# VectorE statistics stage of the mixer: an added scaled-variance operation inside the per-half variance step

A Trainium2 kernel in raw Bass, reviewed for correctness before it was run.

## The reference

~~~python
import numpy as np
import jax
import jax.numpy as jnp
def _softmax(x, axis=-1):
    return jax.nn.softmax(x, axis=axis)
def _gelu(x):
    return jax.nn.gelu(x, approximate=True)
def _silu(x):
    return jax.nn.silu(x)
def _sigmoid(x):
    return jax.nn.sigmoid(x)
def _layernorm(x, axis=-1, eps=1e-05):
    m = jnp.mean(x, axis=axis, keepdims=True)
    v = jnp.var(x, axis=axis, keepdims=True)
    return (x - m) / jnp.sqrt(v + eps)
def _scatter_add(tgt, idx, src, axis=0):
    return tgt.at[idx].add(src)
def _segment_sum(src, seg, n):
    return jax.ops.segment_sum(src, seg, n)
kernel_name = 'mk_decoder_preln_d1_seqx_r4_0d55a5'
def setup_inputs(seed: int=0):
    np.random.seed(seed)
    _w = jnp.asarray
    def _rec_inputs():
        import jax
        import jax.numpy as jnp
        _rk = jax.random.key(seed)
        x = 0.0002417 + 0.9998 * jax.random.normal(jax.random.fold_in(_rk, 1), (4, 1024, 256), jnp.float32)
        _lenS = 1024 - jax.random.randint(jax.random.fold_in(_rk, 7), (4,), 0, max(1, 1024 // 4) + 1, jnp.int32)
        _lenS2 = 64 - jax.random.randint(jax.random.fold_in(_rk, 8), (4,), 0, max(1, 64 // 4) + 1, jnp.int32)
        _ctx_1024P = jax.random.normal(jax.random.fold_in(_rk, 11), (4, 16, 256), jnp.float32)
        _ctx_1024c = jax.random.dirichlet(jax.random.fold_in(_rk, 511), 0.3 * jnp.ones((16,), jnp.float32), (4, 64))
        _ctx_1024t = jnp.einsum('bsk,bkd->bsd', _ctx_1024c, _ctx_1024P)
        _ctx_1024t = _ctx_1024t * jax.lax.rsqrt(jnp.mean(jnp.square(_ctx_1024t)) + 1e-12) * 0.953939
        ctx_1024 = 7.22013e-05 + 1.00017 * (_ctx_1024t + 0.3 * jax.random.normal(jax.random.fold_in(_rk, 611), (4, 64, 256), jnp.float32))
        return (x, ctx_1024)
    x, ctx_1024 = _rec_inputs()
    def _L0_attn_setup():
        import jax, jax.numpy as jnp
        import numpy as np
        BSZ, T, DM, N = (8, 1024, 256, 64)
        LN_EPS = 1e-05
        key = jax.random.key(seed)
        ks = jax.random.split(key, 7)
        return {'x': jax.random.normal(ks[0], (BSZ, T, DM), jnp.float32), 'log_A': jax.random.normal(ks[1], (DM, N), jnp.float32) * 0.01 - 4.0, 'B_param': jax.random.normal(ks[2], (DM, N), jnp.float32) * 0.01, 'C_param': jax.random.normal(ks[3], (DM, N), jnp.float32) * 0.01, 'D_param': jnp.ones((DM,), jnp.float32), 'log_dt': jax.random.normal(ks[4], (DM,), jnp.float32) * 0.01 - 4.0, 'ln_gamma': jnp.ones((DM,), jnp.float32), 'ln_beta': jnp.zeros((DM,), jnp.float32), 'W_out': jax.random.normal(ks[5], (DM, DM), jnp.float32) / np.sqrt(DM).astype(np.float32), 'b_out': jnp.zeros((DM,), jnp.float32)}
    _L0_attn_all = _L0_attn_setup()
    _L0_attn_in = {k: v for k, v in _L0_attn_all.items() if k in ('log_A', 'B_param', 'C_param', 'D_param', 'log_dt', 'ln_gamma', 'ln_beta', 'W_out', 'b_out')}
    del _L0_attn_all
    def _L0_xattn_setup():
        import jax, jax.numpy as jnp
        import numpy as np
        N, S, E, H = (4, 512, 256, 16)
        D = E // H
        key = jax.random.key(seed)
        k1, k2, k3, k4 = jax.random.split(key, 4)
        return {'values': jax.random.normal(k1, (N, S, E), dtype=jnp.float32), 'keys': jax.random.normal(k2, (N, S, E), dtype=jnp.float32), 'query': jax.random.normal(k3, (N, S, E), dtype=jnp.float32), 'W_out': jax.random.normal(k4, (E, E), dtype=jnp.float32) * (1.0 / np.sqrt(E)), 'b_out': jnp.zeros((E,), dtype=jnp.float32)}
    _L0_xattn_all = _L0_xattn_setup()
    _L0_xattn_in = {k: v for k, v in _L0_xattn_all.items() if k in ('W_out', 'b_out')}
    del _L0_xattn_all
    def _L0_ffn_setup():
        import jax, jax.numpy as jnp
        import numpy as np
        D_IN, D_HID = (256, 1024)
        def _ternary(key, shape):
            return jax.random.randint(key, shape, -1, 2).astype(jnp.float32)
        def _tlin(x, w, s):
            return jnp.einsum('bsi,oi->bso', x, w) * s
        key = jax.random.key(seed)
        ks = jax.random.split(key, 12)
        inv = lambda fan: 1.0 / np.sqrt(fan).astype(np.float32)
        return {'x': jax.random.normal(ks[0], (4, 512, D_IN), dtype=jnp.float32), 'w1_w': _ternary(ks[1], (D_HID, D_IN)), 'w1_s': jax.random.uniform(ks[2], (D_HID,), dtype=jnp.float32) * inv(D_IN), 'w2_w': _ternary(ks[3], (D_HID, D_IN)), 'w2_s': jax.random.uniform(ks[4], (D_HID,), dtype=jnp.float32) * inv(D_IN), 'h1_w': _ternary(ks[5], (D_HID, D_HID)), 'h1_s': jax.random.uniform(ks[6], (D_HID,), dtype=jnp.float32) * inv(D_HID), 'h2_w': _ternary(ks[7], (D_HID, D_HID)), 'h2_s': jax.random.uniform(ks[8], (D_HID,), dtype=jnp.float32) * inv(D_HID), 'w3_w': _ternary(ks[9], (D_IN, D_HID)), 'w3_s': jax.random.uniform(ks[10], (D_IN,), dtype=jnp.float32) * inv(D_HID)}
    _L0_ffn_all = _L0_ffn_setup()
    _L0_ffn_in = {k: v for k, v in _L0_ffn_all.items() if k in ('w1_w', 'w1_s', 'w2_w', 'w2_s', 'h1_w', 'h1_s', 'h2_w', 'h2_s', 'w3_w', 'w3_s')}
    del _L0_ffn_all
    return {'x': x, 'ctx_1024': ctx_1024, 'L0_attn_log_A': _L0_attn_in['log_A'], 'L0_attn_B_param': _L0_attn_in['B_param'], 'L0_attn_C_param': _L0_attn_in['C_param'], 'L0_attn_D_param': _L0_attn_in['D_param'], 'L0_attn_log_dt': _L0_attn_in['log_dt'], 'L0_attn_ln_gamma': _L0_attn_in['ln_gamma'], 'L0_attn_ln_beta': _L0_attn_in['ln_beta'], 'L0_attn_W_out': _L0_attn_in['W_out'], 'L0_attn_b_out': _L0_attn_in['b_out'], 'L0_xattn_W_out': _L0_xattn_in['W_out'], 'L0_xattn_b_out': _L0_xattn_in['b_out'], 'L0_ffn_w1_w': _L0_ffn_in['w1_w'], 'L0_ffn_w1_s': _L0_ffn_in['w1_s'], 'L0_ffn_w2_w': _L0_ffn_in['w2_w'], 'L0_ffn_w2_s': _L0_ffn_in['w2_s'], 'L0_ffn_h1_w': _L0_ffn_in['h1_w'], 'L0_ffn_h1_s': _L0_ffn_in['h1_s'], 'L0_ffn_h2_w': _L0_ffn_in['h2_w'], 'L0_ffn_h2_s': _L0_ffn_in['h2_s'], 'L0_ffn_w3_w': _L0_ffn_in['w3_w'], 'L0_ffn_w3_s': _L0_ffn_in['w3_s']}
def reference(x, ctx_1024, L0_attn_log_A, L0_attn_B_param, L0_attn_C_param, L0_attn_D_param, L0_attn_log_dt, L0_attn_ln_gamma, L0_attn_ln_beta, L0_attn_W_out, L0_attn_b_out, L0_xattn_W_out, L0_xattn_b_out, L0_ffn_w1_w, L0_ffn_w1_s, L0_ffn_w2_w, L0_ffn_w2_s, L0_ffn_h1_w, L0_ffn_h1_s, L0_ffn_h2_w, L0_ffn_h2_s, L0_ffn_w3_w, L0_ffn_w3_s):
    import jax
    import jax.numpy as jnp
    def _L0_attn_ref(x, log_A, B_param, C_param, D_param, log_dt, ln_gamma, ln_beta, W_out, b_out):
        import jax, jax.numpy as jnp
        import numpy as np
        BSZ, T, DM, N = (8, 1024, 256, 64)
        LN_EPS = 1e-05
        residual = x
        mu = jnp.mean(x, axis=-1, keepdims=True)
        var = jnp.mean(jnp.square(x - mu), axis=-1, keepdims=True)
        xn = (x - mu) / jnp.sqrt(var + LN_EPS) * ln_gamma + ln_beta
        dt = jnp.exp(log_dt)
        dA = jnp.exp(-jnp.exp(log_A) * dt[:, None])
        dB = B_param * dt[:, None]
        def step(h, u):
            h = dA * h + dB * u[..., None]
            y = jnp.einsum('dn,bdn->bd', C_param, h) + D_param * u
            return (h, y)
        h0 = jnp.zeros((x.shape[0], x.shape[2], dA.shape[1]), x.dtype)
        _, ys = jax.lax.scan(step, h0, jnp.swapaxes(xn, 0, 1))
        y = jnp.swapaxes(ys, 0, 1)
        y = jnp.einsum('btd,ed->bte', y, W_out) + b_out
        return residual + y
    def _L0_xattn_ref(values, keys, query, W_out, b_out):
        import jax, jax.numpy as jnp
        import numpy as np
        N, S, E, H = (4, 512, 256, 16)
        D = E // H
        n = query.shape[0]
        v = values.reshape(n, -1, H, D)
        k = keys.reshape(n, -1, H, D)
        q = query.reshape(n, -1, H, D)
        energy = jnp.einsum('nqhd,nkhd->nhqk', q, k)
        attn = jax.nn.softmax(energy / jnp.sqrt(jnp.float32(D)), axis=-1)
        out = jnp.einsum('nhqk,nkhd->nqhd', attn, v).reshape(n, -1, E)
        return out @ W_out.T + b_out
    def _L0_ffn_ref(x, w1_w, w1_s, w2_w, w2_s, h1_w, h1_s, h2_w, h2_s, w3_w, w3_s):
        import jax, jax.numpy as jnp
        import numpy as np
        D_IN, D_HID = (256, 1024)
        def _ternary(key, shape):
            return jax.random.randint(key, shape, -1, 2).astype(jnp.float32)
        def _tlin(x, w, s):
            return jnp.einsum('bsi,oi->bso', x, w) * s
        h = jax.nn.silu(_tlin(x, w1_w, w1_s)) * _tlin(x, w2_w, w2_s)
        h = jax.nn.gelu(_tlin(h, h1_w, h1_s), approximate=False)
        h = jax.nn.gelu(_tlin(h, h2_w, h2_s), approximate=False)
        return _tlin(h, w3_w, w3_s)
    x = x + _L0_attn_ref(_layernorm(x, axis=-1), L0_attn_log_A, L0_attn_B_param, L0_attn_C_param, L0_attn_D_param, L0_attn_log_dt, L0_attn_ln_gamma, L0_attn_ln_beta, L0_attn_W_out, L0_attn_b_out)
    x = x + _L0_xattn_ref(ctx_1024, ctx_1024, _layernorm(x, axis=-1), L0_xattn_W_out, L0_xattn_b_out)
    x = x + _L0_ffn_ref(_layernorm(x, axis=-1), L0_ffn_w1_w, L0_ffn_w1_s, L0_ffn_w2_w, L0_ffn_w2_s, L0_ffn_h1_w, L0_ffn_h1_s, L0_ffn_h2_w, L0_ffn_h2_s, L0_ffn_w3_w, L0_ffn_w3_s)
    return x
_drawn_inputs = setup_inputs
def setup_inputs(seed=0):
    import zlib
    import numpy as np
    out = dict(_drawn_inputs(seed))
    spreads = {'L0_attn_D_param': (1.0, 0.2),
     'L0_attn_ln_gamma': (1.0, 0.2),
     'L0_attn_ln_beta': (0.0, 0.1),
     'L0_attn_b_out': (0.0, 0.1),
     'L0_xattn_b_out': (0.0, 0.1)}
    factors = {}
    for name, (base, spread) in spreads.items():
        noise = np.random.default_rng([zlib.crc32(name.encode()), seed]).standard_normal(out[name].shape)
        drawn = base * np.exp(spread * noise) if base else spread * noise
        out[name] = jnp.asarray(drawn.astype(out[name].dtype))
    for name, factor in factors.items():
        out[name] = (out[name] * factor).astype(out[name].dtype)
    return out
~~~

## The kernel before

This version passed the check below.

Parts that the change does not touch are left out, as marked.

~~~python
import math
import numpy as np
import concourse.bass as bass
from concourse import mybir
from contextlib import ExitStack
F32 = mybir.dt.float32
F32R = mybir.dt.float32r
I32 = mybir.dt.int32
ACT = mybir.ActivationFunctionType
ALU = mybir.AluOpType
AX = mybir.AxisListType
P = 128
BATCH, T, DM = 4, 1024, 256
N = 64
L = 64
CH = T // L
BC = BATCH * CH
TOK = BATCH * T
TILES = TOK // P
KEYS, HEADS, HD = 64, 16, 16
HID = 1024
BLK = 512
NBLK = TOK // BLK
TPB = BLK // P
EPS = 1e-5
DH = DM // P
HC = HID // P
OCT = 8
GRP = 16
NGRP = P // GRP
NOCT = P // OCT
SB = 16
STAGE = {0: 3, 4: 0, 1: 2}
EXP_AT = {0: 1, 1: 2, 2: 4, 3: 5, 4: 3, 5: 6, 6: 7, 7: 8}
LAG = 2
ACT_SHARE = 16
ACT_STATS = (8, 16)
ROWS_AT = 3
PAD = L
PARTS = ((0, 0), (0, 1), (1, 0), (1, 1), (0, 2), (1, 2), (0, 3), (1, 3))
def mixer_parts(nc, ctx, a, t):
# ... lines 42 to 46 left out
    def sem(name):
        return ctx.enter_context(nc.semaphore(name))
    tok = nc.alloc_sbuf_tensor_at("tok", [P, BATCH, P, CH], F32, offset=t["zone_a"])
    GG = nc.alloc_sbuf_tensor_at("GG", [P, P, L], F32, offset=t["zone_a"] + 4 * P * BC)
    GGf = GG[:, :, :].rearrange("p d m -> p (d m)")
    EE = nc.alloc_sbuf_tensor_at("EE", [P, P, N], F32, offset=t["zone_e"])
# ... lines 53 to 58 left out
    stn = sb("stn", [P, TILES, 6], "d")
    mvn = sb("mvn", [P, TILES, 2], "d")
    scan = nc.alloc_sbuf_tensor_at("scan", [P, 2, BLK], F32, offset=t["x1t_at"])
    dec = sb("dec", [P, P, CH], "d")
# ... lines 63 to 72 left out
    spread = sb("spread", [P, 2, BC], "d")
    rs, ng = spread[:, 0, :], spread[:, 1, :]
    svn = sb("svn", [P, TILES], "d")
    rsm = sb("rsm", [P, TILES], "d")
# ... lines 77 to 80 left out
    dtc = sb("dtc", [P, 4], "d")
    tsum = sb("tsum", [P, 2, SB], "d")
    ttw = [nc.alloc_sbuf_tensor_at(f"tt{k}", [P, 2 * GRP * PAD], F32, offset=t[n]) for k, n in enumerate(("w1_at", "w2_at"))]
    TT_AT = [(ring, GRP * PAD * k) for k in range(4)] + [(w, GRP * PAD * k) for w in ttw for k in range(2)]
    TT = [w[:, at:at + GRP * PAD] for w, at in TT_AT]
# ... lines 86 to 147 left out
            e.wait_ge(k_ev, h + 1)
            for v in range(4):
                c = (P * (1 - h) + 32 * v) * PAD
                e.dma_start(kr[0, c:c + 32 * PAD].rearrange("(q m) -> q m", q=4), ksb[v:P:32, h, :]).then_inc(kr_st, 16)
        e.wait_ge(kr_st, 128)
        e.wait_ge(kr_pad, 16)
        for g in range(NGRP):
            if g == 6:
                e.wait_ge(nat_v, 1)
            tt_load(e, g)
            if g in (1, 3, 5):
                entries_load(e, (5, 6, 7)[g // 2])
        e.dma_start(bo[:, :], a["ab"].partition_broadcast(P)).then_inc(wo_in, 16)
        e.dma_start(woT[:, :, :], a["aW"]).then_inc(wo_in, 16)
        for n in ("xW", "keys", "scl"):
            e.dma_start(t[n], a[n]).then_inc(k_in, 16)
    def sync_core(e):
        e.wait_ge(h_ps, NOCT)
        for n in ("w1", "w2", "w3"):
            e.dma_start(t["d" + n], a[n]).then_inc(w_d, 16)
        e.dma_start(t["dh1"], a["h1"]).then_inc(h1_d, 16)
        e.wait_ge(w_d, 48)
        e.wait_ge(w_ps, NOCT)
        for n in ("w1", "w2", "w3"):
            e.dma_start(t[n].bitcast(F32), t["d" + n]).then_inc(w_in, 16)
    def sync_hidden(e):
        e.wait_ge(h1_d, 16)
        e.dma_start(t["h1"].bitcast(F32), t["dh1"]).then_inc(w_in, 16)
        e.dma_start(t["dh2"], a["h2"]).then_inc(h2_d, 16)
    def x1_store(e, i):
        e.wait_ge(x1a, i)
        e.dma_start(x1d[i], xres[:, 4 * i:4 * i + 4, :].rearrange("p j d -> p (j d)")).then_inc(x1_st, 16)
    def mask(e, g):
        e.wait_ge(xr_T_in[g], 48)
        for h in range(2):
            e.wait_ge(t_mask, 2 * g + h)
            v = TT[g][L * h:L * h + L, :].rearrange("p (d t) -> p d t", d=GRP)
            e.affine_select(out=v, in_=v, compare_op=ALU.is_ge, fill=0.0, base=L - 1,
                            pattern=[[0, GRP], [-1, L]], channel_multiplier=-1).then_inc(t_mask, 1)
    def bias(e, tile):
        e.wait_ge(base, tile + 1)
        e.tensor_tensor(xres[:, tile, :], xres[:, tile, :], bo[:, :], ALU.add).then_inc(base_b, 1)
    def gpsimd_prep(e):
        e.memset(ident[:, :], 0.0).then_inc(const, 1)
        e.memset(rev[:, :], 0.0).then_inc(const, 1)
        e.memset(pick[:, :], 0.0).then_inc(const, 1)
        e.memset(mhalf[:, :], -0.5).then_inc(const, 1)
        for h in range(2):
            e.wait_ge(const, 4 + h)
            e.iota(esc[L * h:L * h + L, :], [[0, 1]], base=-L, channel_multiplier=1, allow_small_or_imprecise_dtypes=True).then_inc(const, 1)
        e.wait_ge(const, 6)
        e.memset(pick[:, 3:4], 1.0).then_inc(const, 1)
        e.wait_ge(const, 7)
        e.affine_select(out=ident[:, :], in_=ident[:, :], compare_op=ALU.not_equal, fill=1.0, base=0,
                        pattern=[[-1, P]], channel_multiplier=1).then_inc(const, 1)
        for h in range(2):
            blk = rev[64 * h:64 * h + 64, 64 * h:64 * h + 64]
            e.wait_ge(const, 8 + h)
            e.affine_select(out=blk, in_=blk, compare_op=ALU.not_equal, fill=1.0, base=-63,
                            pattern=[[1, 64]], channel_multiplier=1).then_inc(const, 1)
        e.wait_ge(const, 10)
        e.dma_start(kr[:, DM * PAD:DM * PAD + L], rev[0:1, L:2 * L]).then_inc(kr_pad, 16)
        def power(b):
            here = slice(SB * b, SB * b + SB)
            e.wait_ge(sv_rdy, b + 1)
            e.tensor_tensor(rn[:, 0, here], sv[:, here], mhalf[:, 0:SB], ALU.pow).then_inc(powd, 1)
        e.wait_ge(d_in, 32)
        e.wait_ge(w_row, 2)
        e.wait_ge(g_row, 7)
        for row in (0, N):
            v = GG[row:row + 1, :, L - 1]
            e.tensor_tensor(v, v, edit[row:row + 1, 0, :], ALU.add).then_inc(d_add, 1)
        e.wait_ge(d_add, 2)
        power(0)
        e.wait_ge(k_ps, 1)
        e.wait_ge(powd, 1)
        for row in (0, N):
            e.tensor_copy(GG[row:row + 1, :, L - 1], edit[row:row + 1, 1, :]).then_inc(g_back, 1)
        e.wait_ge(g_back, 2)
        power(1)
        e.wait_ge(nat_v, 1)
        e.wait_ge(powd, 2)
        e.tensor_tensor(rsm[:, :], svn[:, :], mhalf[:, :], ALU.pow).then_inc(natural, 1)
        e.wait_ge(natural, 1)
    def gpsimd_core(e):
        e.wait_ge(z_h, 3)
        for g in range(NGRP):
            mask(e, g)
        e.wait_ge(t_mask, 2 * NGRP)
        e.wait_ge(wo_in, 32)
        for tile in range(TILES):
            bias(e, tile)
    def scalar(e):
        e.wait_ge(coef_in, 32)
        e.activation(dtc[:, 2:4], dtc[:, 0:2], ACT.Exp).then_inc(exps, 1)
        e.activation(natA, natA, ACT.Exp).then_inc(exps, 1)
        e.wait_ge(coef_t, 1)
        e.activation(pk[:, 0, :], alT, ACT.Exp, scale=-1.0).then_inc(pk_done, 1)
        for k in range(1, 6):
            e.activation(pk[:, k, :], alT, ACT.Exp, scale=-float(2 ** k)).then_inc(pk_done, 1)
        e.activation(a64[:, :], alT, ACT.Exp, scale=-float(L)).then_inc(pk_done, 1)
        e.wait_ge(pk_done, 7)
        e.activation(dec[:, :, 1:CH], a64[:, :].unsqueeze(2).to_broadcast([P, P, CH - 1]), ACT.Copy).then_inc(dec_rdy, 1)
        e.wait_ge(g_row, 1)
        for row in (0, N):
            e.activation(edit[row:row + 1, 1, :], GG[row:row + 1, :, L - 1], ACT.Copy).then_inc(w_row, 1)
        def tile_stats(first, until):
            here, n = slice(first, until), until - ACT_STATS[0]
            e.wait_ge(xr_in[first // 4], 16)
            if n > 4:
                e.wait_ge(t_var, n - 4)
            for j in range(first, until):
                e.activation(junk[j % 4], xres[:, j, :], ACT.Copy, accum_out=tsum[:, 0, j:j + 1]).then_inc(t_sum, 1)
            e.wait_ge(t_sum, n)
            e.activation(tsum[:, 1, here], tsum[:, 0, here], ACT.Copy, scale=-1.0 / (16 * DM)).then_inc(t_mean, 1)
            e.activation(mvn[:, here, 0], tsum[:, 0, here], ACT.Copy, scale=1.0 / DM).then_inc(t_mean, 1)
            e.wait_ge(t_mean, n // 2)
            for j in range(first, until):
                e.activation(junk[j % 4], xres[:, j, :], ACT.Square, bias=tsum[:, 1, j:j + 1], scale=1.0 / 16, accum_out=mvn[:, j, 1:2]).then_inc(t_var, 1)
        def row_evac():
            e.wait_ge(k_ps, 1)
            for h in range(2):
                e.activation(ksb[:, h, :], kps[h], ACT.Copy).then_inc(k_ev, 1)
        def norm_apply(b):
            e.wait_ge(spr, 4 * b + 4)
            for c in range(2 * SB * b, 2 * SB * b + ACT_SHARE):
                if c == ROWS_AT:
                    row_evac()
                if c % CH == 0:
                    e.wait_ge(x_in[c // CH], 32)
                v = tok[:, c // CH, :, c % CH]
                e.activation(v, v, ACT.Identity, bias=ng[:, c:c + 1], scale=rs[:, c:c + 1]).then_inc(z_rdy, 1)
        def spread_exp(g):
            e.wait_ge(e_ps, 1)
            e.activation(EE[:, GRP * g:GRP * g + GRP, :].rearrange("p d n -> p (d n)"), pair[STAGE[g]][:, :], ACT.Exp, scale=esc[:, :]).then_inc(e_rdy, 1)
        def entry_exp(g):
            e.wait_ge(E_in[g], 32)
            v = EE[:, GRP * g:GRP * g + GRP, :].rearrange("p d n -> p (d n)")
            e.activation(v, v, ACT.Exp, scale=esc[:, :]).then_inc(e_rdy, 1)
        def residual_base(j):
            e.activation(xres[:, j, :], xres[:, j, :], ACT.Identity, bias=ngn[:, j:j + 1], scale=rsn[:, j:j + 1]).then_inc(base, 1)
        for first in range(*ACT_STATS, 4):
            tile_stats(first, first + 4)
        e.wait_ge(const, 10)
        norm_apply(0)
        norm_apply(1)
        for g in (0, 1, 4):
            spread_exp(g)
        done = 0
        for o in range(NOCT):
            e.wait_ge(y_ps, o + 1)
            e.activation(tok[:, :, OCT * o:OCT * o + OCT, :], yps[o % 4].rearrange("p (i b c) -> p b i c", i=OCT, b=BATCH), ACT.Copy).then_inc(y_out, 1)
            if o % 2 == 0 and o < 10:
                entry_exp((2, 3, 5, 6, 7)[o // 2])
            if o == 2:
                e.wait_ge(natural, 3)
            until = 0 if o < 2 else min(2 * o - 2 + 2 * max(0, o - 7), TILES)
            for j in range(done, until):
                residual_base(j)
            done = until
    def y_evac(e, i):
        e.wait_ge(y_t, i + 1)
        if i >= 4:
            e.wait_ge(pr_ps, i - 3)
        e.activation(yT[i % 4].rearrange("p (h c t) -> p c h t", h=DH, c=8),
                     y_bank(i).rearrange("p (c h t) -> p c h t", c=8, h=DH), ACT.Copy).then_inc(y_tev, 1)
    def vector(e):
        e.memset(dec[:, :, 0], 0.0).then_inc(dec0, 1)
        e.wait_ge(exps, 2)
        for u, h in enumerate((1, 0)):
            e.tensor_scalar(al2[:, u, :], natA[:, h, :], dtc[:, 2 + h:3 + h], None, ALU.mult).then_inc(coef, 1)
        e.tensor_tensor(natB, natB, natC, ALU.mult).then_inc(coef, 1)
        e.wait_ge(coef, 3)
        for u, h in enumerate((1, 0)):
            e.tensor_scalar(w2[:, u, :], natB[:, h, :], dtc[:, 2 + h:3 + h], None, ALU.mult).then_inc(coef, 1)
        e.wait_ge(coef_t, 1)
        e.tensor_copy(GG[:, :, L - 1:L], wT.unsqueeze(2)).then_inc(g_row, 1)
        def double(k):
            n = 2 ** k
            e.wait_ge(pk_done, k + 1)
            e.wait_ge(g_row, k + 1)
            e.tensor_tensor(GG[:, :, L - 2 * n:L - n], GG[:, :, L - n:L], pk[:, k, :].unsqueeze(2).to_broadcast([P, P, n]), ALU.mult).then_inc(g_row, 1)
        def stats(first, until):
            for j in range(first, until):
                if j % 4 == 0:
                    e.wait_ge(xr_in[j // 4], 16)
                e.bn_stats(stn[:, j, :], xres[:, j, :]).then_inc(stat, 1)
                n = j if j < SB else j - (ACT_STATS[1] - ACT_STATS[0])
                if j % SB >= 2:
                    e.wait_ge(stat, n - 1)
                    e.bn_aggr(mvn[:, j - 2, :], stn[:, j - 2, :]).then_inc(aggr, 1)
        def last_two(b):
            until, n = (ACT_STATS[0], TILES)[b], ACT_STATS[0] + SB * b
            for j in (until - 2, until - 1):
                e.wait_ge(stat, n - (until - 1 - j))
                e.bn_aggr(mvn[:, j, :], stn[:, j, :]).then_inc(aggr, 1)
        def variances(b):
            if b == 0:
                e.wait_ge(t_var, ACT_STATS[1] - ACT_STATS[0])
            e.wait_ge(aggr, ACT_STATS[0] + SB * b)
            here = slice(SB * b, SB * b + SB)
            e.tensor_scalar(sv[:, here], mvn[:, here, 1], 1.0 + EPS, EPS * EPS, ALU.mult, ALU.add).then_inc(sv_rdy, 1)
        def spreads(b):
            here = slice(SB * b, SB * b + SB)
            e.wait_ge(powd, b + 1)
            e.scalar_tensor_tensor(rn[:, 1, here], mvn[:, here, 0], -1.0, rn[:, 0, here], ALU.mult, ALU.mult).then_inc(shift, 1)
            e.wait_ge(shift, b + 1)
            for h in range(2):
                for u in range(2):
                    e.tensor_copy(spread[L * h:L * h + L, :, 2 * SB * b + u:2 * SB * (b + 1):2], rn[L * u:L * u + L, :, here]).then_inc(spr, 1)
        def norms(b):
            e.wait_ge(spr, 4 * b + 4)
            for c in range(2 * SB * b + ACT_SHARE, 2 * SB * (b + 1)):
                if c % CH == 0 or c == 2 * SB * b + ACT_SHARE:
                    e.wait_ge(x_in[c // CH], 32)
                v = tok[:, c // CH, :, c % CH]
                e.tensor_scalar(v, v, rs[:, c:c + 1], ng[:, c:c + 1], ALU.mult, ALU.add).then_inc(z_dve, 1)
        def part(b, q):
            return tok[:, 2 * b:2 * b + 2, 32 * q:32 * q + 32, :]
        def gamma(n):
            b, q = PARTS[n]
            e.wait_ge(z_rdy, ACT_SHARE * (b + 1))
            e.wait_ge(z_dve, (2 * SB - ACT_SHARE) * (b + 1))
            e.tensor_tensor(part(b, q), part(b, q), gam[:, 32 * q:32 * q + 32].unsqueeze(1).unsqueeze(3).to_broadcast([P, 2, 32, CH]), ALU.mult).then_inc(z_h, 1)
        def beta(n):
            b, q = PARTS[n]
            e.wait_ge(z_h, n + 1)
            e.tensor_tensor(part(b, q), part(b, q), bet[:, 32 * q:32 * q + 32].unsqueeze(1).unsqueeze(3).to_broadcast([P, 2, 32, CH]), ALU.add).then_inc(z_b, 1)
        for k in range(4):
            double(k)
        stats(0, 4)
        double(4)
        stats(4, ACT_STATS[0])
        last_two(0)
        double(5)
        variances(0)
        stats(SB, SB + 8)
        spreads(0)
        stats(SB + 8, TILES)
        last_two(1)
        variances(1)
        e.tensor_scalar(svn[:, :], mvn[:, :, 1], EPS, None, ALU.add).then_inc(nat_v, 1)
        norms(0)
        spreads(1)
        e.wait_ge(bc_in, 64)
        gamma(0)
        beta(0)
        gamma(1)
        beta(1)
        norms(1)
        gamma(2)
        beta(2)
        e.wait_ge(dec0, 1)
        e.wait_ge(dec_rdy, 1)
        gamma(3)
        for o in range(NOCT):
            decay = dec[:, OCT * o:OCT * o + OCT, :].rearrange("p d c -> p (d c)")
            e.wait_ge(h_ps, o + 1)
            if o >= 2:
                e.wait_ge(y_ps, o - 1)
            for b in range(BATCH):
                seq = slice(OCT * CH * b, OCT * CH * (b + 1))
                ins = e.tensor_tensor_scan(scan[:, o % 2, seq], decay, hps[o % 2][:, seq], 0.0, ALU.mult, ALU.add)
            ins.then_inc(h_scan, 1)
            if o % 2 == 0 and 3 + o // 2 < len(PARTS):
                beta(3 + o // 2)
            elif o % 2 == 1 and 4 + o // 2 < len(PARTS):
                gamma(4 + o // 2)
            if o == 1:
                e.wait_ge(natural, 1)
                e.tensor_scalar(rsn[:, :], rsm[:, :], 1.0, None, ALU.add).then_inc(natural, 1)
                e.scalar_tensor_tensor(ngn[:, :], mvn[:, :, 0], -1.0, rsm[:, :], ALU.mult, ALU.mult).then_inc(natural, 1)
    def x1_add(e, i):
        e.wait_ge(base_b, 4 * i + 4)
        e.wait_ge(pr_ps, i + 1)
        v = xres[:, 4 * i:4 * i + 4, :].rearrange("p j d -> p (j d)")
        e.tensor_tensor(t["x1t"][:, :] if i == 1 else v, p_bank(i)[:, :], v, ALU.add).then_inc(x1a, 1)
    def tensor(e):
        e.wait_ge(const, 10)
        e.wait_ge(coef, 5)
        e.transpose(alT, al2[:, :, :].rearrange("p u n -> p (u n)"), ident[:, :])
        e.transpose(wT, w2[:, :, :].rearrange("p u n -> p (u n)"), ident[:, :]).then_inc(coef_t, 1)
        e.wait_ge(g_row, 7)
        e.wait_ge(d_add, 2)
        e.wait_ge(pk_done, 7)
        e.wait_ge(w_row, 2)
        for v in range(4):
            for q in range(4):
                for h in range(2):
                    c = (v * 32 + q * 8) * L
                    ins = e.matmul(kps[h][32 * q:32 * q + 32, :], pick[N * h:N * h + N, 3 - v:35 - v], GGf[N * h:N * h + N, c:c + 8 * L], start=(v == 0), stop=(v == 3))
        ins.then_inc(k_ps, 1)
        e.wait_ge(t_var, ACT_STATS[1] - ACT_STATS[0])
        for i in range(GRP):
            for g, h, u in ((0, 0, 0), (4, 1, 1), (0, 1, 0), (4, 0, 1), (1, 0, 0), (1, 1, 0)):
                rows, c = slice(N * u, N * u + N), GRP * g + i
                ins = e.matmul(pair[STAGE[g]][L * h:L * h + L, N * i:N * i + N], ident[rows, c:c + 1].to_broadcast([N, L]), al2[rows, 1 - h, :], start=True, stop=True)
        ins.then_inc(e_ps, 1)
        e.wait_ge(k_ev, 2)
        e.wait_ge(dec0, 1)
        e.wait_ge(z_b, 2)
        for k in range(5):
            e.matmul(hps[k % 2].rearrange("p (a d) -> p a d", a=4), ident[:, :], dec[:, :, 0].unsqueeze(1).to_broadcast([P, 4, P]), start=True, stop=True)
        def state(o, c):
            i = OCT * o + c
            for h in range(2):
                rhs = tok[L * h:L * h + L, :, i, 0:CH - 1]
                rows = slice(N * (1 - h), N * (2 - h))
                out = hps[o % 2][rows, :].rearrange("p (b d c) -> p d b c", b=BATCH, d=OCT)[:, c, :, 1:CH]
                ins = e.matmul(out, EE[L * h:L * h + L, i, :], rhs, start=True, stop=True)
            return ins
        def within(o, c):
            i = OCT * o + c
            for h in range(2):
                rows = slice(L * h, L * h + L)
                ins = e.matmul(yps[o % 4][rows, c * BC:(c + 1) * BC].rearrange("p (b c) -> p b c", b=BATCH), TT[o // 2 % 8][rows, (i % GRP) * PAD:(i % GRP) * PAD + L], tok[rows, :, i, :], start=(c == 0), stop=False)
            return ins
        def carried(o, c):
            i = OCT * o + c
            for h in range(2):
                rows, other = slice(L * h, L * h + L), slice(N * (1 - h), N * (2 - h))
                ins = e.matmul(yps[o % 4][rows, c * BC:(c + 1) * BC], GG[other, i, :], scan[other, o % 2, :].rearrange("p (b d c) -> p d b c", b=BATCH, d=OCT)[:, c], start=False, stop=(c == OCT - 1))
            return ins
        e.wait_ge(z_b, 3)
        e.wait_ge(e_rdy, 1)
        for c in range(OCT):
            ins = state(0, c)
        ins.then_inc(h_ps, 1)
        for o in range(NOCT + 1):
            if o < NOCT and o % 2 == 0:
                e.wait_ge(t_mask, o + 2)
            if o + 1 < NOCT and o % 2 == 1:
                e.wait_ge(e_rdy, EXP_AT[o // 2 + 1])
            if o + 1 < NOCT and o % 4 == 3:
                e.wait_ge(z_b, (4, 6, 8)[o // 4])
            if o >= 1:
                e.wait_ge(h_scan, o)
            if o == 0:
                e.wait_ge(e_rdy, EXP_AT[1])
            if o == 1:
                e.wait_ge(g_back, 2)
            if o == 2:
                e.wait_ge(e_rdy, EXP_AT[4])
            if 4 <= o < NOCT:
                e.wait_ge(y_out, o - 3)
            for c in range(OCT + LAG):
                if c < OCT and o + 1 < NOCT:
                    ins = state(o + 1, c)
                    if c == OCT - 1:
                        ins.then_inc(h_ps, 1)
                if c < OCT and o < NOCT:
                    ins = within(o, c)
                    if c == OCT - 1:
                        ins.then_inc(w_ps, 1)
                if c == LAG and o >= 1:
                    e.wait_ge(w_ps, o)
                if c >= LAG and o >= 1:
                    ins = carried(o - 1, c - LAG)
                    if c == OCT + LAG - 1:
                        ins.then_inc(y_ps, 1)
    def y_turn(e, i):
        if i < 2:
            e.wait_ge(y_out, NOCT)
        else:
            e.wait_ge(y_tev, (1, 2, 3, 5, 6, 7)[i - 2])
        bank = y_bank(i)
        for c in range(8):
            ins = e.transpose(bank[:, c * P:(c + 1) * P], tok[:, i // 2, :, 8 * (i % 2) + c], rev[:, :])
        ins.then_inc(y_t, 1)
    def y_project(e, i, tiles=range(TPB)):
        e.wait_ge(y_tev, i + 1)
        if i in (2, 3, 4):
            e.wait_ge(x1a, i - 1)
        elif i in (6, 7):
            e.wait_ge(x1a, i - 2)
        for j in tiles:
            for h in range(DH):
                ins = e.matmul(p_bank(i)[:, j * DM:(j + 1) * DM], yT[i % 4][:, h * BLK + j * P:h * BLK + (j + 1) * P],
                               woT[:, h, :], start=(h == 0), stop=(h == DH - 1))
            if i == 0 and j == 1:
                ins.then_inc(p0_ps, 1)
        if tiles[-1] == TPB - 1:
            ins.then_inc(pr_ps, 1)
    return {"sync_mixer": sync_mixer, "sync_core": sync_core, "sync_hidden": sync_hidden, "gpsimd_prep": gpsimd_prep, "gpsimd_core": gpsimd_core, "scalar": scalar,
            "vector": vector, "tensor": tensor, "x1_store": x1_store, "y_evac": y_evac, "x1_add": x1_add, "y_turn": y_turn, "y_project": y_project,
            "x1_st": x1_st, "x1a": x1a, "w_in": w_in, "k_in": k_in, "w_d": w_d, "h2_d": h2_d, "pr_ps": pr_ps, "p0_ps": p0_ps, "y_tev": y_tev,
            "base_b": base_b, "h_scan": h_scan, "y_out": y_out, "xres": xres, "temps": take["d"]}
def exact_weights_parts(nc, ctx, a, t, out_done):
    def sb(name, shape, dt=F32):
        return ctx.enter_context(nc.sbuf_tensor(name, shape, dt))
    def sem(name):
        return ctx.enter_context(nc.semaphore(name))
    turned = {n: t[n].bitcast(F32) for n in ("w1", "w2", "w3", "h1", "h2")}
    ha = sb("haX", [P, HC, BLK])
    hb = sb("hbX", [P, HC, BLK])
    zT = sb("zTX", [P, DH * BLK])
    xt = sb("xtX", [P, TPB * DM])
    nat = sb("natX", [P, TPB, DM])
    sg = sb("sgX", [P, 2, BLK])
    st = sb("stX", [P, TPB, 6])
    mv = sb("mvX", [P, TPB, 2])
    lnv = sb("lnvX", [P, 3, TPB])
    ve, rs, mh = lnv[:, 0, :], lnv[:, 1, :], lnv[:, 2, :]
    pair, ident, scl = t["pair"], t["ident"], t["scl"]
    h_ps = [pair[k // 2][:, 512 * (k % 2):512 * (k % 2) + 512] for k in range(4)]
# ... lines 553 to 568 left out
    def exact_gpsimd(e, needed):
        with e.If(needed):
# ... lines 571 to 573 left out
            with e.Fori(0, NBLK) as i:
                e.wait_ge(var_rdy, i + 1)
                e.tensor_tensor(rs, ve, mh, ALU.pow).then_inc(rstd, 1)
    def exact_scalar(e, needed):
        with e.If(needed):
# ... lines 579 to 592 left out
    def exact_vector(e, needed):
        with e.If(needed):
            with e.Fori(0, NBLK) as i:
# ... lines 596 to 605 left out
                for m in range(TPB):
                    e.tensor_scalar(nat[:, m, :], xt[:, m * DM:(m + 1) * DM], mv[:, m, 0:1], rs[:, m:m + 1], ALU.subtract, ALU.mult).then_inc(nat_rdy, 1)
                for m in range(HC):
                    e.wait_ge(sg_rdy, 8 * i + (m + 1))
                    e.scalar_tensor_tensor(ha[:, m, :], pair[m % 2][:, 512:1024], sc2[:, m:m + 1], sg[:, m % 2, :], ALU.mult, ALU.mult).then_inc(gate_rdy, 1)
                e.wait_ge(o_t, i + 1)
                e.tensor_tensor(xt[:, :], pair[1][:, :], xt[:, :], ALU.add).then_inc(fin, 1)
# ... lines 613 to 653 left out
def layer_program(nc, ctx, a, t):
# ... lines 655 to 660 left out
    def sem(name):
        return ctx.enter_context(nc.semaphore(name))
# ... lines 663 to 679 left out
    lnv = sb("lnv", [P, 3, TPB], "s")
    ve, rs, mh = lnv[:, 0, :], lnv[:, 1, :], lnv[:, 2, :]
    red = sb("red", [P, 3, 2, 8], "s")
    bits = sb("bits", [P, DM], "s", I32)
# ... lines 684 to 700 left out
    S = {n: sem("f_" + n) for n in names}
    def blk_rows(d, i):
        return d[bass.ds(i, 1)].rearrange("a p m -> (a p) m")
    CHECK, LAST_CHECK, FLAG_AT = [10, 11, 12], [1, 2, 3], 10
    TURN = [2, 5, 8, 11]
    SCORES_AT = [1, 3, 6]
    VALUES_AT = [6, 12]
# ... lines 708 to 778 left out
    def _(e):
# ... lines 780 to 791 left out
        def rstd(n):
            e.wait_ge(S["var_rdy"], n + 1)
            e.tensor_tensor(rs, ve, mh, ALU.pow).then_inc(S["rstd"], 1)
        def out_bias(j):
            e.wait_ge(S["nat_rdy"], 8 * j + 4)
# ... lines 797 to 799 left out
        def keys(j):
            e.wait_ge(S["sc_ps"], 4 * j)
            for h in range(DH):
                src = keysT[:, bass.ds(j % NBLK // (T // BLK) * (DH * KEYS) + h * KEYS, KEYS)].unsqueeze(1).to_broadcast([P, 4, KEYS])
                e.tensor_tensor(kblk[:, h * 256:(h + 1) * 256].rearrange("p (g k) -> p g k", g=4), src,
                                hmask[:, :].unsqueeze(2).to_broadcast([P, 4, KEYS]), ALU.mult).then_inc(S["k_rdy"], 1)
        def values_clear(j):
            e.wait_ge(S["v_in"], 32 * j + 32)
# ... lines 808 to 932 left out
    def _(e):
# ... lines 934 to 946 left out
        def normed(n):
# ... lines 948 to 950 left out
            for m in range(TPB):
                e.tensor_scalar(nat[:, m, :], src[:, m * DM:(m + 1) * DM], mv[:, m, 0:1], rs[:, m:m + 1], ALU.subtract, ALU.mult).then_inc(S["nat_rdy"], 1)
        def tile_stats(n, k):
            e.bn_stats(st[:, k, :], rows(0)[:, k * DM:(k + 1) * DM]).then_inc(S["stat2"], 1)
# ... lines 955 to 1005 left out
        def normalised(j, u):
# ... lines 1007 to 1011 left out
            e.wait_ge(S["rcp"], 4 * j + (u + 1))
            e.tensor_tensor(p4, p4, spread(2), ALU.mult).then_inc(S["p_rdy"], 1)
        def residual(j):
            e.wait_ge(S["wo_ps"], j)
# ... lines 1016 to 1043 left out
        def out_half(i, k):
# ... lines 1045 to 1048 left out
            e.tensor_tensor(prob[:, k, :].rearrange("p (m d) -> p m d", m=2), pair[2][:, here].rearrange("p (m d) -> p m d", m=2),
                            srow[:, :].unsqueeze(1).to_broadcast([P, 2, DM]), ALU.mult).then_inc(S["scaled"], 1)
            if k == 0:
                e.wait_ge(S["xr_in"], 16 * i + 16)
            e.wait_ge(S["scaled"], 2 * i + (k + 1))
            e.tensor_tensor(xr[:, here], prob[:, k, :], xr[:, here], ALU.add).then_inc(S[("fin", "fin_b")[k]], 1)
        def gate(i, m):
            e.wait_ge(S["sg_rdy"], 8 * i + (m + 1))
            e.wait_ge(S["lo"], 24 * i + max(m - 1, 0))
            e.scalar_tensor_tensor(vb[:, m % 2, :], pair[m % 2][:, 512:1024], sc2[:, m:m + 1], sg[:, m % 2, :],
                                   ALU.mult, ALU.mult).then_inc(S["v_rdy"], 1)
        def body(i, attn, more):
            j = i + 1
# ... lines 1062 to 1346 left out
def decoder_layer(nc, a):
    with ExitStack() as ctx:
        t = {}
        t["ident"] = ctx.enter_context(nc.sbuf_tensor("ident", [P, P], F32))
        t["pair"] = [ctx.enter_context(nc.psum_tensor(f"pair{k}", [P, 1024], F32)) for k in range(4)]
        t["flag"] = ctx.enter_context(nc.sbuf_tensor("flag", [1, 1], I32))
        kr_h = nc.dram_tensor("kernel_rows", [1, DM * PAD + L], F32, kind="Internal")
        al_h = nc.dram_tensor("alpha_rows", [DM, N], F32, kind="Internal")
        t["kr_h"], t["kr"], t["alS_h"], t["alS"] = kr_h, kr_h.ap(), al_h, al_h.ap()
        t["flag_col"] = nc.dram_tensor("flag_column", [P, 1], I32, kind="Internal").ap()
        t["x1d"] = nc.dram_tensor("x1_rows", [NBLK, P, TPB * DM], F32, kind="Internal").ap()
        t["x2d"] = nc.dram_tensor("x2_rows", [NBLK, P, TPB * DM], F32, kind="Internal").ap()
        for n, shape in (("scl", [P, 4 * HC + DH]), ("xW", [P, DH, DM]), ("keys", [P, BATCH * DH * KEYS])):
            h = ctx.enter_context(nc.sbuf_tensor(n, shape, F32))
            t[n] = h[tuple(slice(None) for _ in shape)]
        for n, shape in (("w1", [P, DH, HID]), ("w2", [P, DH, HID]), ("w3", [P, HC, DM]), ("h1", [P, HC, HID]), ("h2", [P, HC, HID])):
# ... lines 1363 to 1365 left out
            t[n + "T"] = ctx.enter_context(nc.sbuf_tensor(n + "_turned", shape, F32R))
            t[n] = t[n + "T"][:, :, :]
            t["d" + n] = nc.dram_tensor("d_" + n, shape, F32, kind="Internal").ap()
# ... lines 1369 to 1401 left out
def kernel(**inputs):
# ... lines 1403 to 1406 left out
    for name, v in layouts(**inputs).items():
        arrays[f"in_{name}"] = v
        aps[name] = nc.dram_tensor(f"in_{name}", v.shape, F32, kind="ExternalInput").ap()
    aps["out"] = nc.dram_tensor("out", (NBLK, P, TPB * DM), F32, kind="ExternalOutput").ap()
# ... lines 1411 to 1415 left out
~~~

## The change

Each call of `variances(b)` gains one small VectorE operation ahead of the existing computation of `sv`. It takes the variances of the first eight tiles from `mvn` and multiplies them by the per-partition scalars `rs[:,0:1]` and `ng[:,0:1]` in one two-op `tensor_scalar`. The result goes into the eight columns of `tsum` that the ScalarE statistics do not use. The rest of the normalisation chain, from `sv` through the power to the spread scale and shift, stays as it was.

~~~diff
--- before.py
+++ after.py
@@ -344,8 +344,9 @@
         def variances(b):
             if b == 0:
                 e.wait_ge(t_var, ACT_STATS[1] - ACT_STATS[0])
             e.wait_ge(aggr, ACT_STATS[0] + SB * b)
+            e.tensor_scalar(tsum[:, 0, 0:8], mvn[:, 0:8, 1], rs[:,0:1],ng[:,0:1], ALU.mult, ALU.mult)
             here = slice(SB * b, SB * b + SB)
             e.tensor_scalar(sv[:, here], mvn[:, here, 1], 1.0 + EPS, EPS * EPS, ALU.mult, ALU.add).then_inc(sv_rdy, 1)
         def spreads(b):
             here = slice(SB * b, SB * b + SB)
~~~

## The check

The check is the build for the chip, then a run in the instruction-level simulator with its race detector on. The run must end, and the outputs must be finite and agree with the reference within bounds. The ways it can end:

A. it passes
B. a data race: two accesses to the same memory (SBUF, PSUM or DRAM) that nothing orders, a PSUM bank conflict among them
C. a semaphore race: a wait that different increments can meet, or an increment or clear that is not ordered with a wait and can change what the wait sees
D. deadlock or hang: instructions wait on each other for ever, whether the build finds the cycle, the simulator stops, or the run times out
E. NaN or inf turns up in an output or on the way
F. wrong values: finite, but they differ from the reference by more than the check allows
G. a read of memory that was never written or still holds another tile's data, or an access out of bounds
H. the build refuses the kernel: no space, an operand or instruction that the hardware rules do not allow, or a check of the builder such as low-precision accumulation
I. the chip stops the program with an error

## The review, before the run

The change is one unsignalled VectorE instruction, run twice: in `variances(0)` and in `variances(1)`.

**Output `tsum[:, 0, 0:8]`.** `ACT_STATS = (8, 16)`, so `tile_stats` writes and reads only columns 8 to 15 of `tsum[:, 0, ...]` and `tsum[:, 1, ...]`. Columns 0 to 7 have no reader and no other writer in the code shown. There is no overlap with ScalarE, and no arithmetic path leads from here to `out`. Wrong values in the output are therefore unlikely.

**Input `mvn[:, 0:8, 1]`.** VectorE `bn_aggr` writes tiles 0 to 7. `e.wait_ge(aggr, ACT_STATS[0] + SB * b)` precedes the new line and requires 8 on the first call. `stats(0,4)`, `stats(4,8)` and `last_two(0)` give exactly 2 + 4 + 2 = 8. Safe.

**Inputs `rs[:,0:1]` and `ng[:,0:1]`.** These are columns 0 of `spread[:, 0, :]` and `spread[:, 1, :]`. The only writer visible is `spreads(b)`: `e.tensor_copy(spread[L * h:L * h + L, :, 2 * SB * b + u:...:2], ...)`. Column 0 is written by the `u = 0` copies of `spreads(0)`.

The order on VectorE is `double(5)`, `variances(0)`, `stats(SB, SB + 8)`, `spreads(0)`. The first new instruction thus runs before any write of `spread`.

The order cannot turn out otherwise. `spreads(0)` waits for `powd >= 1`; GpSimd raises it in `power(0)` after `sv_rdy >= 1`; `sv_rdy` comes from the instruction just after the new one. The scalars are derived from the variances that this step is still producing.

`spread` comes from the "d" temporaries through `sb(...)`, with no load or memset shown. A region cursor (`take["d"]`) suggests that it has its own bytes. On the first call all 128 partitions therefore read two never-written scalars, which the simulator holds as NaN. The eight products are NaN too.

**Does a dead result save it?** Only if the simulator lets such a read pass silently. The kernel suggests that its author did not rely on that. The tail of `kr` is filled with zeros under `kr_pad`, although `mask` later replaces the part of the Toeplitz window that reaches past the last row. If the read is caught, it fails at this instruction, before any output exists.

**Second call.** `variances(1)` runs after `spreads(0)`, so column 0 is written. There is no direct wait on `spr`, but `wait_ge(aggr, 24)` depends on later VectorE instructions. The kernel already relies on in-order completion, as in the single `h_scan` increment after four scans. `spreads(1)` writes columns 32 to 63 only. ScalarE's `norm_apply` only reads `rs` and `ng`. No race found.

**Write after read on `spread`.** `spreads(0)` overwrites what the first call read. Its `powd` wait is chained through `sv_rdy`, raised by a later instruction of the same engine. Ordered.

**Semaphores.** The new instruction has no increment and adds no wait. Counts of `sv_rdy` (2), `aggr`, `powd` and `spr` (8) do not change. No deadlock and no ambiguous wait.

**Legality.** Two fp32 `[P, 1]` scalars in one `tensor_scalar` already occur in `norms`. The shapes agree, `[P, 8]` against `[P, 8]`. All operands are SBUF tensors starting at partition 0, so no PSUM bank is involved. The build should accept it.

**Least trusted place:** `rs[:,0:1],ng[:,0:1]` in `variances(0)`, one step ahead of their only writer. The open question is whether the report names the unwritten read or the NaN it produces. The read comes first.

Chances: A 0.20, B 0.04, C 0.01, D 0.01, E 0.21, F 0.01, G 0.49, H 0.02, I 0.01.

Forecast: G

## The result

The version read memory that it had not written, or went out of bounds.

~~~text
RuntimeError: Attempt to read data for sbuf tensor spread_73 (id: 40) accessed memory that's uninitialized
~~~

## The repair

A later version passed the same check. Against the failing version:

~~~diff
--- before.py
+++ after.py
@@ -204,18 +204,19 @@
             blk = rev[64 * h:64 * h + 64, 64 * h:64 * h + 64]
             e.wait_ge(const, 8 + h)
             e.affine_select(out=blk, in_=blk, compare_op=ALU.not_equal, fill=1.0, base=-63,
                             pattern=[[1, 64]], channel_multiplier=1).then_inc(const, 1)
         e.wait_ge(const, 10)
         e.dma_start(kr[:, DM * PAD:DM * PAD + L], rev[0:1, L:2 * L]).then_inc(kr_pad, 16)
         def power(b):
             here = slice(SB * b, SB * b + SB)
             e.wait_ge(sv_rdy, b + 1)
+            e.tensor_scalar(tsum[:, 0, 0:8], mhalf[:, 0:8], 1e-36, 1e-18, ALU.is_lt, ALU.mult)
             e.tensor_tensor(rn[:, 0, here], sv[:, here], mhalf[:, 0:SB], ALU.pow).then_inc(powd, 1)
         e.wait_ge(d_in, 32)
         e.wait_ge(w_row, 2)
         e.wait_ge(g_row, 7)
         for row in (0, N):
             v = GG[row:row + 1, :, L - 1]
             e.tensor_tensor(v, v, edit[row:row + 1, 0, :], ALU.add).then_inc(d_add, 1)
         e.wait_ge(d_add, 2)
         power(0)
@@ -339,19 +340,18 @@
         def last_two(b):
             until, n = (ACT_STATS[0], TILES)[b], ACT_STATS[0] + SB * b
             for j in (until - 2, until - 1):
                 e.wait_ge(stat, n - (until - 1 - j))
                 e.bn_aggr(mvn[:, j, :], stn[:, j, :]).then_inc(aggr, 1)
         def variances(b):
             if b == 0:
                 e.wait_ge(t_var, ACT_STATS[1] - ACT_STATS[0])
             e.wait_ge(aggr, ACT_STATS[0] + SB * b)
-            e.tensor_scalar(tsum[:, 0, 0:8], mvn[:, 0:8, 1], rs[:,0:1],ng[:,0:1], ALU.mult, ALU.mult)
             here = slice(SB * b, SB * b + SB)
             e.tensor_scalar(sv[:, here], mvn[:, here, 1], 1.0 + EPS, EPS * EPS, ALU.mult, ALU.add).then_inc(sv_rdy, 1)
         def spreads(b):
             here = slice(SB * b, SB * b + SB)
             e.wait_ge(powd, b + 1)
             e.scalar_tensor_tensor(rn[:, 1, here], mvn[:, here, 0], -1.0, rn[:, 0, here], ALU.mult, ALU.mult).then_inc(shift, 1)
             e.wait_ge(shift, b + 1)
             for h in range(2):
                 for u in range(2):
~~~

## Which parts matter

Each of these was run through the same check:

- only the part of the repair at lines 213 to 213 (from `e.tensor_tensor(rn[:, 0, here], sv[:, here], mhalf[:, 0:SB], ALU.pow).`) of the failing version: read memory that it had not written, or went out of bounds, as before
- only the part of the repair at lines 348 to 348 (from `e.tensor_scalar(tsum[:, 0, 0:8], mvn[:, 0:8, 1], rs[:,0:1],ng[:,0:1], `) of the failing version: passed the check

## Why

The fault is one line in `variances(b)`:

`e.tensor_scalar(tsum[:, 0, 0:8], mvn[:, 0:8, 1], rs[:,0:1],ng[:,0:1], ALU.mult, ALU.mult)`

Its two scalars are views of one tensor: `rs, ng = spread[:, 0, :], spread[:, 1, :]`. The instruction therefore reads column 0 of both halves of `spread`, on all 128 partitions.

The only writer of `spread` in the printed code is the `tensor_copy` in `spreads(b)`. Its destination is `spread[L * h:L * h + L, :, 2 * SB * b + u:2 * SB * (b + 1):2]`. For `b = 0` and `u = 0` this covers the even columns 0 to 30, on partitions 0 to 63 for `h = 0` and 64 to 127 for `h = 1`. Column 0 is first written there.

VectorE runs `double(5)`, `variances(0)`, `stats(SB, SB + 8)`, `spreads(0)`, in that order. The new line in `variances(0)` stands before the first write of column 0. When it runs, nothing has written the bytes it needs. The message agrees: it names `spread_73` and says that the read "accessed memory that's uninitialized".

The order is forced. `spreads(0)` waits for `powd` at 1. GpSimd raises `powd` in `power(0)` only after `sv_rdy` reaches 1. `sv_rdy` is raised by the `tensor_scalar` into `sv`, which follows the new line in the same function. A wait on `spr` put in front of the new line would not help. The waiter would be VectorE inside `variances(0)`, and the increments it waits for stand later on the same engine, in `spreads(0)`. By the code that would hang (not run).

The second call, `variances(1)`, comes after `spreads(0)`, so column 0 holds data by then. Only the first call can meet unwritten bytes.

The runs of parts decide between the two halves of the repair. Removing the line from `variances` passes by itself. Adding `e.tensor_scalar(tsum[:, 0, 0:8], mhalf[:, 0:8], 1e-36, 1e-18, ALU.is_lt, ALU.mult)` to `power` fails as before. The `power` line therefore has nothing to do with the fault. It reads `mhalf`, which GpSimd filled with `-0.5` earlier under `const`, and takes immediates for its scalars, so it has no unwritten input.

The removal cures the fault and does not merely silence the check. The offending read no longer exists, and nothing shown depended on its result. `tile_stats` uses `tsum` only at tiles 8 to 15, because `ACT_STATS = (8, 16)`, so columns 0 to 7 had no reader in the code shown.

Three things stay open. The message does not say whether the `rs` or the `ng` scalar was caught; both lie in `spread` and both were unwritten. It also gives no call, so placing the failure in `variances(0)` rests on code order. Whether the same instruction would pass after `spreads(0)` is not run.

## On a chip

By the printed code, a chip would take no harm in its outputs: the instruction would multiply by whatever bytes lay in `spread` and write to `tsum[:, 0, 0:8]`, which no printed line reads. The cost would be one needless VectorE instruction in each of the two calls. This rests on the code alone; what unwritten SBUF holds on a chip is shown nowhere.

## The review in hindsight

The review forecast G, and the run agrees. The deciding step was to treat `rs` and `ng` as views of `spread`, find `spreads(b)` as the only visible writer, and set the VectorE order against it: "The first new instruction thus runs before any write of `spread`." It then closed the escape by following `powd` and `sv_rdy` back to the instruction after the new one.

It rightly kept two questions apart. The result is dead, which makes wrong values unlikely, but the read itself still happens.

One support was weak. To judge whether the simulator lets such a read pass, it argued from the zero fill of `kr` under `kr_pad` and from how the Toeplitz window reaches past the last row. The load that shapes that window, `tt_load`, is among the lines left out, and a habit of the kernel says little about the checker. That step was not needed.

It left 0.21 on E because it was unsure whether the read or a NaN product would be reported. The message names the read.

## What to carry to other kernels

When an instruction is inserted into an existing chain, list every operand, scalar operands included, resolve each view to its tensor, and find the first write of the bytes it reads and what orders that write against the new line. A function called once per half has to be checked for its first call separately: a later call can be well supplied while the first reads bytes that nothing has written. A result that nobody reads does not excuse the read, as the run here stopped on the input. If the first write depends on a signal that the same engine raises after the new line, a wait in front of the line cannot repair the order: the read has to move or go, or the bytes need an earlier write.
